# A change to a kernel

A Trainium2 kernel in raw Bass. Each change is traced through the code before it is run; then its result is given, and at the end why.

## The inputs

From the reference program:

~~~python
kernel_name = 'mk_flamingo_gated_d1_seqx_r2_88a314'
~~~

The reference program's inputs, by name, type and shape:

~~~text
x: float32 [4, 2048, 512]
ctx_1024: float32 [4, 128, 512]
g_xattn: float32 [1]
g_ffn: float32 [1]
L0_xattn_Wq: float32 [512, 512]
L0_xattn_bq: float32 [512]
L0_xattn_Wk: float32 [512, 512]
L0_xattn_bk: float32 [512]
L0_xattn_Wv: float32 [512, 512]
L0_xattn_bv: float32 [512]
L0_ffn_Wr: float32 [512, 8]
L0_ffn_br: float32 [8]
L0_ffn_W1: float32 [8, 512, 2048]
L0_ffn_b1: float32 [8, 2048]
L0_ffn_W2: float32 [8, 2048, 512]
L0_ffn_b2: float32 [8, 512]
~~~

## The kernel

This version passes the check below. Parts that the changes do not touch are left out, as marked.

~~~python
from contextlib import ExitStack
import concourse.bass as bass
from concourse import mybir
F32 = mybir.dt.float32
F32R = mybir.dt.float32r
U32 = mybir.dt.uint32
ALU = mybir.AluOpType
ACT = mybir.ActivationFunctionType
AX_X = mybir.AxisListType.X
P = 128
BATCH, SEQ, D = 4, 2048, 512
KEYS = 128
HIDDEN = 2048
EXPERTS = 8
KD = D // P
B32 = 32
NB = P // B32
ROWS = 512
TPB = ROWS // P
BLOCKS = BATCH * SEQ // ROWS
BPS = SEQ // ROWS
TILES = BLOCKS * TPB
TPS = SEQ // P
FC = HIDDEN // P
LEAD = BPS + 1
RING = 4
AHEAD = 3
EPS = 1e-5
NORM = float(D) ** -0.5
BIG = 3.0e38
K_NEWTON = 0.5 ** (1.0 / 3.0)
S_NEWTON = 3.0 * K_NEWTON * K_NEWTON
def gated_block(nc, x, ctx_in, g_xattn, g_ffn, wq, bq, wk, bk, wv, bv, wr, br, w1, b1, w2, b2, ident_in, rank_in, out):
    ctx = ExitStack()
    with ctx:
        def sb(name, shape, dt=F32):
            return ctx.enter_context(nc.sbuf_tensor(name, shape, dt))
        def sem(name):
            return ctx.enter_context(nc.semaphore(name))
        x2_dram = nc.dram_tensor("x2_dram", (TILES, P, D), F32, kind="Internal").ap()
        xn2T_dram = nc.dram_tensor("xn2T_dram", (TILES, P, D), F32, kind="Internal").ap()
# ... lines 42 to 79 left out
        tile_sum = sb("tile_sum", [P, D])
        blk_sums = sb("blk_sums", [P, NB, KD, BPS])
        stats = [sb(f"stats{n}", [P, 6]) for n in (1, 2)]
        mean_var = sb("mean_var", [P, 2, 2])
# ... lines 84 to 93 left out
        def in_w(at, n):
            per = (2 * D + 1) * FC
            flat = w_raw[:].rearrange("p f n -> p (f n)")
            assert (at + 1) * KD * D <= per
            return flat[:, at * KD * D:at * KD * D + KD * n].rearrange("p (k n) -> p k n", k=KD)
# ... lines 99 to 102 left out
        bank = [ctx.enter_context(nc.psum_tensor(f"bank{i}", [P, 512], F32)) for i in range(8)]
        out_bank = bank[0:4]
        h_bank = bank[4:6]
        BESIDE = dict(s=bank[6], pT=bank[6], o=bank[6], xnT=bank[7], router=bank[7])
        ALONE = dict(s=bank[6], pT=bank[5], o=bank[4], xnT=bank[7], router=bank[5])
# ... lines 108 to 126 left out
        tiles_summed = sem("tiles_summed")
        blk_done, seq_done, weighted_done, parts_done, router_mm, logits_done, top_done, reach_done, rank_done, expert_done = (
            sem(n) for n in ("blk_done", "seq_done", "weighted_done", "parts_done", "router_mm", "logits_done", "top_done", "reach_done", "rank_done", "expert_done"))
        w_loaded = [sem(f"w_loaded{f}") for f in range(FC)]
        b2_loaded = sem("b2_loaded")
# ... lines 132 to 136 left out
        def rows_of(w):
            return w.rearrange("(k p) n -> p k n", p=P)
        def loop(eng, lo, hi):
            return nc.Fori(lo, hi, engines=[eng.engine], hint_back_edge=True)
        def held(eng, v):
            return v if type(v) is int else eng.snap(eng.to_reg(v) if eng.engine == mybir.EngineType.SP else v)
        def wait(eng, s, v):
            if type(v) is not int or v > 0:
                eng.wait_ge(s, v)
        def sequence_of(eng, blk):
            return blk // BPS if type(blk) is int else nc.s_assert_within(eng.snap(blk >> 2), 0, BATCH - 1, skip_runtime_bounds_check_because="the loop ends at a fixed block")
        def parity(eng, blk):
            return at(blk % 2 if type(blk) is int else nc.s_assert_within(eng.snap(blk & 1), 0, 1, skip_runtime_bounds_check_because="the loop ends at a fixed block"), 1)
        def at(start, size):
            return slice(start, start + size) if type(start) is int else bass.ds(start, size)
        block = ctx.enter_context(nc.Block())
        @block.sync
        def _(sp):
            x2_blocks = x2_dram.rearrange("(s t) p n -> s p t n", t=TPB)
            xn2T_blocks = xn2T_dram.rearrange("(s t) (i r) (a kc) -> s a r (t i) kc", t=TPB, r=B32, a=NB)
            def load_x(m, q):
                sp.dma_start(x_ring[:, q, :], x[m, q]).then_inc(x_loaded[q], 16)
            def store_x2(m, q):
                n = held(sp, 4 * m + q + 1)
                wait(sp, x2_done, n)
                sp.dma_start(x2_dram[n - 1], x_ring[:, q, :]).then_inc(x2_stored[q], 16)
            def store_xn2T(m, q):
                n = held(sp, 4 * m + q + 1)
                wait(sp, xn2T_done, n)
                sp.dma_start(xn2T_dram[n - 1], xn2T_st[:, q % 2]).then_inc(xn2T_stored[q % 2], 16)
            def stores(m, q):
                first = type(m) is int and m == 0
                if q > 0:
                    store_x2(m, q - 1)
                elif not first:
                    store_x2(m - 1, 3)
                if q > 1:
                    store_xn2T(m, q - 2)
                elif not first:
                    store_xn2T(m - 1, q + 2)
            def load_ahead(m, q, last=False):
                if type(m) is int and m == 0 and q == 0:
                    load_x(m, 3)
                elif q == 0 or not last:
                    stored, normed = held(sp, 16 * (m + 1) if q else 16 * m), held(sp, 4 * m + q)
                    wait(sp, x2_stored[(q + 3) % 4], stored)
                    wait(sp, xn2_done, normed)
                    if q == 0:
                        load_x(m, 3)
                    else:
                        load_x(m + 1, q - 1)
            def load_ctx(b):
                wait(sp, ctxT_mm, held(sp, b))
                sp.dma_start(ctx_seq, ctx_in[b]).then_inc(ctx_loaded, 16)
            def load_chunks(e, f0, f1, used):
                for f in range(f0, f1):
                    if used is not None:
                        wait(sp, w_lo_done, held(sp, used + f + 1))
                    cols = slice(f * P, (f + 1) * P)
                    sp.dma_start(w_raw[:, f, 0:D].rearrange("p (k n) -> p k n", k=KD),
                                 w1[bass.ds(e, 1), :, cols].rearrange("e (k p) n -> p (e k) n", p=P)).then_inc(w_loaded[f], 16)
                    sp.dma_start(w_raw[:, f, D:2 * D], w2[bass.ds(e, 1), cols, :].rearrange("e p n -> p (e n)")).then_inc(w_loaded[f], 16)
                    with nc.allow_non_contiguous_dma(reason="one bias per partition"):
                        sp.dma_start(w_raw[:, f, 2 * D:2 * D + 1],
                                     b1[bass.ds(e, 1), cols].rearrange("e p -> p e")).then_inc(w_loaded[f], 16)
            def load_b2(e, used):
                if used is not None:
                    wait(sp, b2_added, held(sp, used))
                sp.dma_start(b2_cur[:], b2[bass.ds(e, 1), :].rearrange("e n -> (e n)").partition_broadcast(P)).then_inc(b2_loaded, 16)
            def chosen(m):
                wait(sp, expert_done, held(sp, m))
                return sp.value_load(expert[0:1, m:m + 1], min_val=0, max_val=EXPERTS - 1)
            def load_xn2T(s):
                stored, split = held(sp, 32 * s + 32), held(sp, KD * s)
                for par in range(2):
                    wait(sp, xn2T_stored[par], stored)
                wait(sp, xhi_done, split)
                wait(sp, xlo_done, split)
                for a in range(NB):
                    sp.dma_start(xn2T_raw[a * B32:(a + 1) * B32].rearrange("p t k c -> p t (k c)"),
                                 xn2T_blocks[s, a]).then_inc(xn2T_loaded, 16)
            def store_out(s):
                wait(sp, out_bank_free, held(sp, 4 * s + 8))
                sp.dma_start(out[s], x2_blk[:]).then_inc(out_stored, 16)
            def load_x2(s):
                stored, free = held(sp, 16 * s + 16), held(sp, 16 * s)
                for q in range(TPB):
                    wait(sp, x2_stored[q], stored)
                wait(sp, out_stored, free)
                sp.dma_start(x2_blk[:], x2_blocks[s]).then_inc(x2_loaded, 16)
            def ffn_block(s, att=True, last_att=False, switch=False, closing=False):
                if att:
                    stores(s + LEAD, 0)
                if closing:
                    store_x2(BLOCKS - 1, 3)
                    store_xn2T(BLOCKS - 1, 2)
                if not (type(s) is int and s == 0):
                    store_out(s - 1)
                if type(s) is not int or s < BLOCKS - 1:
                    load_xn2T(s + 1)
                load_x2(s)
                if att:
                    load_ahead(s + LEAD, 0, last_att)
                    stores(s + LEAD, 1)
                if closing:
                    store_xn2T(BLOCKS - 1, 3)
                if switch:
                    e = chosen(s + LEAD)
                    load_chunks(e, 0, 4, FC * s)
                if att:
                    load_ahead(s + LEAD, 1, last_att)
                for q in range(2, TPB):
                    if att:
                        stores(s + LEAD, q)
                    if switch:
                        load_chunks(e, 4 * q - 4, 4 * q, FC * s)
                    if att:
                        load_ahead(s + LEAD, q, last_att)
                if switch:
                    load_chunks(e, 12, 16, FC * s)
                    load_b2(e, 4 * s + 4)
# ... lines 258 to 304 left out
            ffn_block(0)
            with loop(sp, 1, 3) as s:
                ffn_block(s)
            ffn_block(3, switch=True)
            with loop(sp, 4, 7) as s:
                ffn_block(s)
            ffn_block(7, switch=True)
            with loop(sp, 8, 10) as s:
                ffn_block(s)
            ffn_block(10, last_att=True)
            ffn_block(11, att=False, switch=True, closing=True)
            with loop(sp, 12, 15) as s:
                ffn_block(s, att=False)
            ffn_block(15, att=False)
            store_out(15)
            sp.wait_ge(out_stored, 16 * BLOCKS)
            for q in range(4):
                sp.wait_ge(x2_stored[q], 16 * BLOCKS)
            for par in range(2):
                sp.wait_ge(xn2T_stored[par], 32 * BLOCKS)
        @block.tensor
        def _(pe):
            def mm(dst, lhsT, rhs, start, stop):
                return pe.matmul(dst, lhsT, rhs, start=start, stop=stop)
            def transpose_xn(n, bk, q=0, m=0):
                wait(pe, xn_done, n)
                if bk is BESIDE and q == 3:
                    wait(pe, logits_done, held(pe, m))
                for k in range(KD):
                    last = pe.transpose(bk["xnT"][:, k * P:(k + 1) * P], xn[:, k * P:(k + 1) * P], ident[:])
                last.then_inc(xnT_mm, 1)
            def scores(n, bk, b, q):
                wait(pe, xnT_done, n)
                if bk is BESIDE:
                    wait(pe, x2_done, held(pe, n - 1))
                if q == 0:
                    wait(pe, m_done, held(pe, b + 1))
                for k in range(KD):
                    last = mm(bk["s"][:, 0:KEYS], xnT[:, k, :], m_all[:, k, at(b * KEYS, KEYS)], k == 0, k == KD - 1)
                last.then_inc(s_mm, 1)
            def transpose_p(n, bk, q, m):
                wait(pe, p_done, n)
                if bk is ALONE and q == 2:
                    wait(pe, logits_done, held(pe, m))
                pe.transpose(bk["pT"][:, 0:P], probs[:], ident[:]).then_inc(pT_mm, 1)
            def attend(n, bk, b, q):
                wait(pe, pT_done, n)
                if bk is ALONE:
                    wait(pe, x2_done, held(pe, n - 1))
                if q == 0:
                    wait(pe, v_done, held(pe, b + 1))
                mm(bk["o"][:], pT[:], v_all[:, at(b, 1), :].rearrange("p o n -> p (o n)"), True, True).then_inc(o_mm, 1)
            def router(m, bk):
                wait(pe, parts_done, held(pe, m))
                mm(bk["router"][0:1, 0:EXPERTS], ones[:], score_parts[:], True, True).then_inc(router_mm, 1)
            def slot_parts(m, q, bk):
                o_bk = BESIDE if type(m) is int and m == LEAD - 1 and q == TPB - 1 else bk
                n = held(pe, 4 * m + q + 1)
                b = sequence_of(pe, m)
                def part0():
                    transpose_xn(n, bk, q, m)
                def part1():
                    scores(n, bk, b, q)
                def part2():
                    transpose_p(n, bk, q, m)
                    if bk is BESIDE and q == 2:
                        router(m, bk)
                def part3():
                    attend(n, o_bk, b, q)
                return part0, part1, part2, part3
            def ctx_transpose(b):
                wait(pe, ctx_loaded, held(pe, 16 * b + 16))
                wait(pe, v_done, held(pe, b))
                for k in range(KD):
                    last = pe.transpose(bank[0][:, k * P:(k + 1) * P], ctx_seq[:, k * P:(k + 1) * P], ident[:])
                last.then_inc(ctxT_mm, 1)
            def keys_part(b, h0, h1):
                if h0 == 0:
                    wait(pe, ctxT_done, held(pe, b + 1))
                    wait(pe, cb_done, held(pe, b))
                for h in range(h0, h1):
                    for k in range(KD):
                        last = mm(bank[1][:, h * P:(h + 1) * P], wk_sb[:, k, h * P:(h + 1) * P], ctxT[:, k, :], k == 0, k == KD - 1)
                if h1 == KD:
                    last.then_inc(k_mm, 1)
            def values_part(b, k0, k1):
                for k in range(k0, k1):
                    last = mm(bank[0][:], ctxT[:, k, :], wv_sb[:, k, :], k == 0, k == KD - 1)
                if k1 == KD:
                    last.then_inc(v_mm, 1)
            def folded_part(b, d0, d1):
                if d0 == 0:
                    wait(pe, k_done, held(pe, b + 1))
                    wait(pe, m_done, held(pe, b))
                for d in range(d0, d1):
                    for h in range(KD):
                        last = mm(bank[2][:, d * P:(d + 1) * P], wqT[:, h, d * P:(d + 1) * P], kT[:, h, :], h == 0, h == KD - 1)
                if d1 == KD:
                    last.then_inc(m_mm, 1)
            def bias_scores(b):
                for h in range(KD):
                    last = mm(bank[1][:, 0:KEYS], bqb[:, h, :], kT[:, h, :], h == 0, h == KD - 1)
                last.then_inc(cb_mm, 1)
            def first_half(b):
                return ([lambda: ctx_transpose(b)] + [lambda h=h: keys_part(b, h, h + 1) for h in range(KD)]
                        + [lambda k=k: values_part(b, k, k + 1) for k in (0, 1)])
            def second_half(b):
                return ([lambda k=k: values_part(b, k, k + 1) for k in (2, 3)]
                        + [lambda d=d: folded_part(b, d, d + 1) for d in range(KD)] + [lambda: bias_scores(b)])
            def keep_clock():
                for _ in range(KD):
                    mm(bank[2][:, 0:P], ident[:], ident[:], True, True)
            def attention_block(m, fill):
                for q in range(TPB):
                    _, part1, part2, part3 = slot_parts(m, q, ALONE)
                    before_scores, after_scores, after_output = fill[q]
                    for piece in before_scores:
                        piece()
                    part1()
                    for piece in after_scores:
                        piece()
                    part2()
                    if not (type(m) is int and m == LEAD - 1 and q == TPB - 1):
                        transpose_xn(held(pe, 4 * m + q + 2), ALONE)
                    part3()
                    if q == 1 and not (type(m) is int and m == 0):
                        router(m, ALONE)
                    for piece in after_output:
                        piece()
            def ffn_up(c, f, xs):
                wait(pe, w_lo_done, held(pe, c + 1))
                wait(pe, h_bank_free, held(pe, c + 1))
                dst, slot = h_bank[f % 2][:], f % RING
                for k in range(KD):
                    hi = w_hi[:, slot, k * P:(k + 1) * P]
                    lo = w_lo[:, slot, k * P:(k + 1) * P]
                    mm(dst, hi, xn2T_hi[:, xs, k, :].rearrange("p o n -> p (o n)"), k == 0, False)
                    mm(dst, hi, xn2T_lo[:, xs, k, :].rearrange("p o n -> p (o n)"), False, False)
                    last = mm(dst, lo, xn2T_hi[:, xs, k, :].rearrange("p o n -> p (o n)"), False, k == KD - 1)
                last.then_inc(h_mm, 1)
            def ffn_down(c, f):
                slot = f % RING
                whi, wlo = w_hi[:, slot, D:2 * D], w_lo[:, slot, D:2 * D]
                n = held(pe, c + 1)
                wait(pe, h_hi_done, n)
                for t in range(TPB):
                    if f == 0:
                        wait(pe, out_bank_free, held(pe, 4 * (c // FC) + t + 1 if type(c) is int else (c >> 2) + t + 1))
                    cols = slice(t * P, (t + 1) * P)
                    mm(out_bank[t][:], h_hi[:, f % 2, cols], whi, f == 0, False)
                    mm(out_bank[t][:], h_hi[:, f % 2, cols], wlo, False, False)
                wait(pe, h_lo_done, n)
                for t in range(TPB):
# ... lines 458 to 461 left out
            def ffn_block(s, att=True, closing=False):
                xs = parity(pe, s)
                wait(pe, xlo_done, held(pe, KD * s + KD))
                for f in range(FC):
                    c = FC * s + f
                    if att and f % 4 == 0:
                        parts = slot_parts(s + LEAD, f // 4, BESIDE)
                    ffn_up(c, f, xs)
                    if f > 0:
                        ffn_down(c - 1, f - 1)
                    if att:
                        parts[f % 4]()
                    if closing and f == 9:
                        router(BLOCKS, BESIDE)
                ffn_down(FC * s + FC - 1, FC - 1)
            def warm_up(n):
                for _ in range(n):
                    mm(bank[7][:, 0:P], probs[:], probs[:], True, True)
# ... lines 480 to 500 left out
            bias_scores(0)
            transpose_xn(1, ALONE)
            values_part(0, 2, KD)
            u = first_half(1)
# ... lines 505 to 526 left out
        def _(act):
            A = nc.scalar.activation
            def ln_v_of(r):
                wait(act, mv_done, r)
                A(ln_v[:], mean_var[:, :, 1], ACT.Ln, bias=eps_c[:]).then_inc(lnv_done, 1)
            def inverse_roots(r):
                wait(act, lnv_done, r)
                A(y_k[:], ln_v[:], ACT.Exp, bias=lnk_c[:], scale=-0.5).then_inc(yk_done, 1)
                wait(act, yk_done, r)
                A(y_sq[:], y_k[:], ACT.Square).then_inc(ysq_done, 1)
            def exp_scores(n):
                wait(act, s_read, n)
                A(probs[:], neg_s[:], ACT.Exp, bias=neg_max[:], scale=-1.0, accum_out=p_sum[:]).then_inc(p_done, 1)
            def copy_pT(n, bk):
                wait(act, pT_mm, n)
                wait(act, o_mm, held(act, n - 1))
                A(pT[:], bk["pT"][:, 0:P], ACT.Copy).then_inc(pT_done, 1)
            def copy_xnT(n, bk):
                wait(act, xnT_mm, n)
                wait(act, s_mm, held(act, n - 1))
                A(xnT[:].rearrange("p k n -> p (k n)"), bk["xnT"][:], ACT.Copy).then_inc(xnT_done, 1)
            def slot_parts(m, q, bk):
                n = held(act, 4 * m + q + 1)
                def part0():
                    copy_xnT(n, bk)
                def part1():
                    r = held(act, n + 1)
                    ln_v_of(r)
                    if bk is BESIDE:
                        exp_scores(n)
                    inverse_roots(r)
                    if bk is ALONE:
                        exp_scores(n)
                def part2():
                    copy_pT(n, bk)
                return part0, part1, part2
            def copy_ctxT(b):
                wait(act, ctxT_mm, held(act, b + 1))
                A(ctxT.rearrange("p k n -> p (k n)"), bank[0][:], ACT.Copy).then_inc(ctxT_done, 1)
            def copy_folded(b):
                wait(act, m_mm, held(act, b + 1))
                A(m_all[:, :, at(b * KEYS, KEYS)], bank[2][:].rearrange("p (k n) -> p k n", k=KD), ACT.Copy).then_inc(m_done, 1)
            def copy_bias(b):
                wait(act, cb_mm, held(act, b + 1))
                A(cb_all[:, at(b * KEYS, KEYS)], bank[1][:, 0:KEYS], ACT.Copy).then_inc(cb_done, 1)
            def split_hi(c, f, b):
                wait(act, w_loaded[f], held(act, 48 * b + 48))
                wait(act, w_slot_free, held(act, c + 1))
                A(w_hi[:, f % RING, :], w_raw[:, f, 0:2 * D], ACT.Copy).then_inc(w_hi_done, 1)
            def split_xn2T(s, k):
                if k == 0:
                    wait(act, xn2T_loaded, held(act, 64 * s + 64))
                par = parity(act, s)
                A(xn2T_hi[:, par, k, :].rearrange("p o (t n) -> p (o t) n", n=B32), xn2T_raw[:, :, k, :], ACT.Copy).then_inc(xhi_done, 1)
            def hidden(c, f):
                n = held(act, c + 1)
                wait(act, h_mm, n)
                A(h_hi[:, f % 2, :], h_bank[f % 2][:], ACT.Relu, bias=b1_cur[:, f:f + 1], scale=-1.0).then_inc(h_hi_done, 1)
                A(h_full[:, f % 2, :], h_bank[f % 2][:], ACT.Relu, bias=b1_cur[:, f:f + 1], scale=-1.0).then_inc(h_bank_free, 1)
            def ffn_block(s, att=True, last=False, closing=False):
                b = sequence_of(act, s)
                b_next = None if last else sequence_of(act, s + 1)
                for f in range(FC):
                    c = FC * s + f
                    if att and f % 4 == 0:
                        parts = slot_parts(s + LEAD, f // 4, BESIDE)
                    hidden(c, f)
                    if att and f % 4 < 3:
                        parts[f % 4]()
                    if closing and f == 1:
                        ln_v_of(TILES + 2)
                        inverse_roots(TILES + 2)
                    if f + AHEAD < FC:
                        split_hi(c + AHEAD, f + AHEAD, b)
                    elif not last:
                        split_hi(c + AHEAD, f + AHEAD - FC, b_next)
                    if not last and f >= 8 and f % 2 == 0:
                        split_xn2T(s + 1, (f - 8) // 2)
            copy_ctxT(0)
            for h in (0, 2):
                act.wait_ge(wqT_mm, h + 1)
                A(wqT[:, h, :], bank[3 + h][:], ACT.Copy).then_inc(wqT_act, 1)
            act.wait_ge(small_in, 16 * 3)
            A(gates[:], gates[:], ACT.Tanh).then_inc(gates_done, 1)
            nc.scalar.preload_act_table_set("natural_log_exp_and_others")
            act.wait_ge(consts_done, 3)
            ln_v_of(1)
            inverse_roots(1)
            copy_folded(0)
            copy_bias(0)
            def attention_block(m, ctxT_at=None, folded_at=None, last=False):
                for q in range(TPB):
                    part0, part1, part2 = slot_parts(m, q, ALONE)
                    part0()
                    if q == ctxT_at:
                        copy_ctxT(m + 1)
                    part1()
                    part2()
                    if q == folded_at:
                        copy_folded(m)
                        copy_bias(m)
                    if last and q in (1, 2):
                        split_xn2T(0, 2 * q - 2)
                        split_xn2T(0, 2 * q - 1)
            attention_block(0, ctxT_at=0)
            with loop(act, 1, BATCH - 1) as m:
                attention_block(m, ctxT_at=2, folded_at=1)
            attention_block(BATCH - 1, folded_at=3)
            attention_block(LEAD - 1, last=True)
            split_hi(0, 0, 0)
            for f in range(1, AHEAD):
                split_hi(f, f, 0)
            with loop(act, 0, BLOCKS - LEAD) as s:
                ffn_block(s)
            ffn_block(BLOCKS - LEAD, att=False, closing=True)
            with loop(act, BLOCKS - LEAD + 1, BLOCKS - 1) as s:
                ffn_block(s, att=False)
            ffn_block(BLOCKS - 1, att=False, last=True)
        @block.vector
        def _(dve):
            V = nc.vector
            def ln_stats(n, w, src):
                V.bn_stats(stats[w][:], src).then_inc(st_done[w], 1)
            def ln_aggregate(w, last):
                agg = V.bn_aggr(mean_var[:, w, :], stats[w][:])
                if last:
                    agg.then_inc(mv_done, 1)
            def ln_rstd(r):
                wait(dve, ysq_done, r)
                V.scalar_tensor_tensor(out=newton[:], in0=mean_var[:, :, 1], scalar=EPS, in1=y_sq[:],
                                       op0=ALU.add, op1=ALU.mult).then_inc(newton_done, 1)
                wait(dve, newton_done, r)
                V.scalar_tensor_tensor(out=neg_rstd[:], in0=newton[:], scalar=S_NEWTON, in1=y_k[:],
                                       op0=ALU.subtract, op1=ALU.mult).then_inc(rstd_done, 1)
                wait(dve, rstd_done, r)
            def ln_apply(w, src, dst, done):
                V.tensor_scalar(dst, src, mean_var[:, w, 0:1], neg_rstd[:, w:w + 1], ALU.subtract, ALU.mult).then_inc(done, 1)
            def output(n, q, bk):
                wait(dve, coef_done, n)
                wait(dve, o_mm, n)
                V.scalar_tensor_tensor(out=x_ring[:, q, :], in0=bk["o"][:], scalar=coef[:], in1=x_ring[:, q, :],
                                       op0=ALU.mult, op1=ALU.add).then_inc(x2_done, 1)
                wait(dve, x2_done, n)
                ln_stats(n, 1, x_ring[:, q, :])
            def slot_parts(m, q, bk, last_tile=False):
                first = type(m) is int and m == 0 and q == 0
                n = held(dve, 4 * m + q + 1)
                b = sequence_of(dve, m)
                keys = at(b * KEYS, KEYS)
                next_q, prev_q = (q + 1) % 4, (q + 3) % 4
                def part0():
                    if not last_tile:
                        wait(dve, x_loaded[next_q], held(dve, 16 * (m + 1) if q < 3 else 16 * (m + 2)))
                        ln_stats(held(dve, n + 1), 0, x_ring[:, next_q, :])
                    if bk is BESIDE and q == 2:
                        score_terms(m)
                    if not first:
                        output(held(dve, n - 1), prev_q, bk)
                    if bk is ALONE and q == 2 and not (type(m) is int and m == 0):
                        choose_expert(m, bk)
                def part1():
                    if not first:
                        wait(dve, st_done[1], held(dve, n - 1))
                    if not last_tile:
                        wait(dve, st_done[0], held(dve, n + 1))
                    if q == 0:
                        wait(dve, cb_done, held(dve, b + 1))
                    wait(dve, p_done, held(dve, n - 1))
                    wait(dve, s_mm, n)
                    V.tensor_tensor(neg_s[:], bk["s"][:, 0:KEYS], cb_all[:, keys], ALU.subtract).then_inc(negs_done, 1)
                    if not first:
                        ln_aggregate(1, last_tile)
                    if not last_tile:
                        ln_aggregate(0, True)
                    wait(dve, negs_done, n)
                    V.tensor_reduce(neg_max[:], neg_s[:], AX_X, ALU.min).then_inc(s_read, 1)
                    if bk is ALONE and q == 1 and not (type(m) is int and m == 0):
                        score_terms(m)
                def normed_x2():
                    if not first:
                        wait(dve, xn2T_done, held(dve, n - 2))
                        ln_apply(1, x_ring[:, prev_q, :], xn2[:], xn2_done)
                def part2():
                    ln_rstd(held(dve, n + 1))
                    if bk is BESIDE:
                        normed_x2()
                    if not last_tile:
                        wait(dve, xnT_mm, n)
                        ln_apply(0, x_ring[:, next_q, :], xn[:], xn_done)
                    if bk is ALONE:
                        normed_x2()
                    wait(dve, p_done, n)
                    V.reciprocal(p_inv[:], p_sum[:]).then_inc(pinv_done, 1)
                    wait(dve, pinv_done, n)
                    V.tensor_scalar(coef[:], p_inv[:], gate_x[:], NORM, ALU.mult, ALU.mult).then_inc(coef_done, 1)
                    if bk is BESIDE and q == 2:
                        choose_expert(m, bk)
                def part3():
                    if not first:
                        if q > 0:
                            transpose_xn2(held(dve, n - 1), q - 1, m)
                        else:
                            transpose_xn2(held(dve, n - 1), 3, m - 1)
                return part0, part1, part2, part3
            def add_bk(b):
                wait(dve, k_mm, held(dve, b + 1))
                V.tensor_tensor(kT, bank[1][:].rearrange("p (k n) -> p k n", k=KD),
                                bk_sb[:].rearrange("p (k o) -> p k o", o=1).to_broadcast([P, KD, P]), ALU.add).then_inc(k_done, 1)
            def add_bv(b):
                wait(dve, v_mm, held(dve, b + 1))
                V.tensor_tensor(v_all[:, at(b, 1), :].rearrange("p o n -> p (o n)"), bank[0][:], bv_sb, ALU.add).then_inc(v_done, 1)
            def attention_block(m, bk_after=None, bv_after=None):
                for q in range(TPB):
                    for part in slot_parts(m, q, ALONE):
                        part()
                    if q == bv_after:
                        add_bv(m)
                    if q == bk_after:
                        add_bk(m + 1)
            def transpose_xn2(n, q, m):
                wait(dve, xn2T_stored[q % 2], held(dve, 32 * m + 16 * (q // 2)))
                wait(dve, tiles_summed, held(dve, 3 * m + (-1, 0, 1, 1)[q]))
                wait(dve, xn2_done, n)
                V.transpose(xn2T_st[:, q % 2].bitcast(U32), xn2[:].rearrange("p (k a c) -> p a k c", k=KD, a=NB).bitcast(U32)).then_inc(xn2T_done, 1)
            def score_terms(m):
                mv = held(dve, m)
                in_seq = (m - 1) % BPS if type(m) is int else nc.s_assert_within(dve.snap((m + (BPS - 1)) & (BPS - 1)), 0, BPS - 1, skip_runtime_bounds_check_because="the loop ends at a fixed block")
                wait(dve, tiles_summed, held(dve, 3 * m))
                V.reduce_sum(blk_sums[:, :, :, at(in_seq, 1)].rearrange("p a k o -> p (a k) o"),
                             tile_sum[:].rearrange("p (g c) -> p g c", c=B32), AX_X).then_inc(blk_done, 1)
                wait(dve, blk_done, mv)
                V.reduce_sum(seq_sums[:].rearrange("p a k -> p (a k)"), blk_sums[:].rearrange("p a k b -> p (a k) b"), AX_X).then_inc(seq_done, 1)
                wait(dve, seq_done, mv)
                V.tensor_tensor(weighted[:].rearrange("p e (a k) -> p e a k", a=NB), wr_sb[:].rearrange("p k a e -> p e a k"),
                                seq_sums[:].rearrange("p (o a) k -> p o a k", o=1).to_broadcast([P, EXPERTS, NB, KD]),
                                ALU.mult).then_inc(weighted_done, 1)
                wait(dve, weighted_done, mv)
                V.reduce_sum(score_parts[:], weighted[:], AX_X).then_inc(parts_done, 1)
            def choose_expert(m, bk):
                mv = held(dve, m)
                wait(dve, router_mm, mv)
                V.scalar_tensor_tensor(out=logits[:], in0=bk["router"][0:1, 0:EXPERTS], scalar=-1.0 / SEQ, in1=br_sb[:],
                                       op0=ALU.mult, op1=ALU.add).then_inc(logits_done, 1)
                wait(dve, logits_done, mv)
                V.reduce_max(top[:], logits[:], AX_X).then_inc(top_done, 1)
                wait(dve, top_done, mv)
                V.scalar_tensor_tensor(out=reach[:], in0=logits[:], scalar=top[:], in1=rank_down[:],
                                       op0=ALU.is_ge, op1=ALU.mult).then_inc(reach_done, 1)
                wait(dve, reach_done, mv)
                V.reduce_max(best_rank[:], reach[:], AX_X).then_inc(rank_done, 1)
                wait(dve, rank_done, mv)
                V.tensor_scalar(expert[:, at(m, 1)], best_rank[:], -1.0, float(EXPERTS), ALU.mult, ALU.add).then_inc(expert_done, 1)
            def hidden_lo(c, f):
                wait(dve, h_bank_free, held(dve, c + 3))
                V.tensor_tensor(h_lo[:, f % 2, :], h_full[:, f % 2, :], h_hi[:, f % 2, :].bitcast(F32),
                                ALU.subtract).then_inc(h_lo_done, 1)
            def split_xn2T(s, k):
                wait(dve, xhi_done, held(dve, KD * s + k + 1))
                par = parity(dve, s)
                V.tensor_tensor(xn2T_lo[:, par, k, :].rearrange("p o (t n) -> p (o t) n", n=B32), xn2T_raw[:, :, k, :],
                                xn2T_hi[:, par, k, :].rearrange("p o (t n) -> p (o t) n", n=B32).bitcast(F32),
                                ALU.subtract).then_inc(xlo_done, 1)
            def add_b2(s, t):
                if t == 0:
                    wait(dve, x2_loaded, held(dve, 16 * s + 16))
                    wait(dve, b2_loaded, held(dve, 16 * (s // BPS + 1) if type(s) is int else 16 * ((s >> 2) + 1)))
                V.scalar_tensor_tensor(out=x2_blk[:, t, :], in0=b2_cur[:], scalar=gate_f[:], in1=x2_blk[:, t, :],
                                       op0=ALU.mult, op1=ALU.add).then_inc(b2_added, 1)
            def finish(s, t):
                if t < TPB - 1:
                    wait(dve, out_mm, held(dve, (TPB - 1) * s + t + 1))
                else:
                    wait(dve, w_slot_free, held(dve, RING + FC * s + FC))
                V.scalar_tensor_tensor(out=x2_blk[:, t, :], in0=out_bank[t][:], scalar=gate_f[:], in1=x2_blk[:, t, :],
                                       op0=ALU.mult, op1=ALU.add).then_inc(out_bank_free, 1)
            def ffn_block(s, att=True, last_att=False, last=False, closing=False):
                for f in range(FC):
                    c = FC * s + f
                    if att and f % 4 == 0:
                        parts = slot_parts(s + LEAD, f // 4, BESIDE, last_att and f == 12)
                    hidden_lo(c, f)
                    if att:
                        parts[f % 4]()
                    if closing and f == 0:
                        output(TILES, 3, BESIDE)
                    if closing and f == 1:
                        wait(dve, st_done[1], TILES)
                        ln_aggregate(1, True)
                    if closing and f == 3:
                        wait(dve, xn2T_done, TILES - 1)
                        ln_rstd(TILES + 2)
                        ln_apply(1, x_ring[:, 3, :], xn2[:], xn2_done)
                        transpose_xn2(TILES, 3, BLOCKS - 1)
                    if closing and f == 8:
                        score_terms(BLOCKS)
                    if closing and f == 9:
                        choose_expert(BLOCKS, BESIDE)
                    if not last and f >= 8 and f % 2 == 0:
                        split_xn2T(s + 1, (f - 8) // 2)
                    if f >= 8 and f % 2 == 1:
                        add_b2(s, (f - 9) // 2)
                wait(dve, b2_added, held(dve, TPB * s + TPB))
                for t in range(TPB):
                    finish(s, t)
            V.memset(probs[:], 0.0).then_inc(warm_done, 1)
            V.memset(eps_c[:], EPS).then_inc(consts_done, 1)
            V.memset(lnk_c[:], LN_K).then_inc(consts_done, 1)
            V.memset(blk_sums[:], 0.0)
            V.memset(ones[:], 1.0)
            V.memset(mean_var[:], 1.0).then_inc(consts_done, 1)
            dve.wait_ge(consts_done, 3)
            dve.wait_ge(x_loaded[0], 16)
            ln_stats(1, 0, x_ring[:, 0, :])
            dve.wait_ge(st_done[0], 1)
            ln_aggregate(0, True)
            dve.wait_ge(bk_in, 16)
            add_bk(0)
            for h in (1, 3):
                dve.wait_ge(wqT_mm, h + 1)
                V.tensor_copy(wqT[:, h, :], bank[3 + h][:]).then_inc(wqT_dve, 1)
            dve.wait_ge(bq_in, 16)
            V.tensor_copy(bqb, bq_sb[:].rearrange("p (k o) -> p k o", o=1).to_broadcast([P, KD, P])).then_inc(consts_done, 1)
# ... lines 849 to 856 left out
            attention_block(0, bk_after=3)
            with loop(dve, 1, BATCH - 1) as m:
                attention_block(m, bk_after=3, bv_after=0)
            attention_block(BATCH - 1, bv_after=0)
            attention_block(LEAD - 1)
            with loop(dve, 0, BLOCKS - LEAD - 1) as s:
                ffn_block(s)
            ffn_block(BLOCKS - LEAD - 1, last_att=True)
            ffn_block(BLOCKS - LEAD, att=False, closing=True)
            with loop(dve, BLOCKS - LEAD + 1, BLOCKS - 1) as s:
                ffn_block(s, att=False)
            ffn_block(BLOCKS - 1, att=False, last=True)
        @block.gpsimd
        def _(pool):
            def add_tile(m, q):
                total, stage = tile_sum[:], xn2T_st[:].rearrange("p o a k c -> p o (a k c)")
                if q == 1 and not (type(m) is int and m == 0):
                    wait(pool, blk_done, held(pool, m))
                if q > 1:
                    wait(pool, tiles_summed, held(pool, 3 * m + q - 1))
                wait(pool, xn2T_done, held(pool, 4 * m + q + 1))
                nc.gpsimd.tensor_tensor(total, stage[:, 0] if q == 1 else total, stage[:, q % 2], ALU.add).then_inc(tiles_summed, 1)
            for q in range(1, TPB):
                add_tile(0, q)
            with loop(pool, 1, LEAD - 1) as m:
                for q in range(1, TPB):
                    add_tile(m, q)
            add_tile(LEAD - 1, 1)
            for k in range(KD):
                pool.wait_ge(xhi_done, k + 1)
                nc.gpsimd.tensor_tensor(xn2T_lo[:, 0, k, :].rearrange("p (t n) -> p t n", n=B32), xn2T_raw[:, :, k, :],
                                        xn2T_hi[:, 0, k, :].rearrange("p (t n) -> p t n", n=B32).bitcast(F32),
                                        ALU.subtract).then_inc(xlo_done, 1)
            def ffn_block(s, end_before=True, begin=True):
                for f in range(FC):
                    wait(pool, w_hi_done, held(pool, FC * s + f + 1))
                    nc.gpsimd.tensor_tensor(w_lo[:, f % RING, :], w_raw[:, f, 0:2 * D],
                                            w_hi[:, f % RING, :].bitcast(F32), ALU.subtract)
                    nc.gpsimd.tensor_copy(b1_cur[:, f:f + 1], w_raw[:, f, 2 * D:2 * D + 1]).then_inc(w_lo_done, 1)
                    if end_before and f in (2, 5):
                        add_tile(s + LEAD - 1, 2 if f == 2 else 3)
                    if begin and f == 14:
                        add_tile(s + LEAD, 1)
            with loop(pool, 0, BLOCKS - LEAD) as s:
                ffn_block(s)
            ffn_block(BLOCKS - LEAD, begin=False)
            with loop(pool, BLOCKS - LEAD + 1, BLOCKS) as s:
                ffn_block(s, end_before=False, begin=False)
LN_K = -0.23104906018664842
_INS = ["x", "ctx_1024", "g_xattn", "g_ffn", "L0_xattn_Wq", "L0_xattn_bq", "L0_xattn_Wk", "L0_xattn_bk",
        "L0_xattn_Wv", "L0_xattn_bv", "L0_ffn_Wr", "L0_ffn_br", "L0_ffn_W1", "L0_ffn_b1", "L0_ffn_W2", "L0_ffn_b2"]
def kernel(**inputs):
    import numpy as np
    import concourse.bacc as bacc
    from concourse.bass_utils import run_bass_kernel_spmd
    nc = bacc.Bacc("TRN2", target_bir_lowering=False, num_devices=1)
    arrays, args = {}, []
    for name in _INS:
        a = np.ascontiguousarray(inputs[name])
        if name == "x":
            a = a.reshape(BLOCKS, TPB, P, D)
        arrays[f"in_{name}"] = a
        args.append(nc.dram_tensor(f"in_{name}", a.shape, mybir.dt.from_np(a.dtype), kind="ExternalInput").ap())
    arrays["identity"] = np.eye(P, dtype=np.float32)
    args.append(nc.dram_tensor("identity", (P, P), F32, kind="ExternalInput").ap())
    arrays["rank_down"] = np.arange(EXPERTS, 0, -1, dtype=np.float32)[None, :]
    args.append(nc.dram_tensor("rank_down", (1, EXPERTS), F32, kind="ExternalInput").ap())
    out = nc.dram_tensor("out", (BLOCKS, TPB, P, D), F32, kind="ExternalOutput").ap()
# ... lines 925 to 928 left out
~~~

## The check

Each version is built for the chip and then run in the instruction-level simulator with its race detector on. The run must end, and the outputs must be finite and agree with the reference within bounds. A version can fail by a data race, a semaphore race, a deadlock, NaN or inf, wrong values, a read of memory that it has not written, or a refusal by the build. The simulator fills memory that was never written with NaN and refuses most reads of bytes that still belong to an earlier tile.

## Change 1, to the kernel above

~~~diff
--- before.py
+++ after.py
@@ -204,7 +204,7 @@
                     wait(sp, b2_added, held(sp, used))
                 sp.dma_start(b2_cur[:], b2[bass.ds(e, 1), :].rearrange("e n -> (e n)").partition_broadcast(P)).then_inc(b2_loaded, 16)
             def chosen(m):
-                wait(sp, expert_done, held(sp, m))
+                wait(sp, expert_done, held(sp, m - (BPS - 1)))
                 return sp.value_load(expert[0:1, m:m + 1], min_val=0, max_val=EXPERTS - 1)
             def load_xn2T(s):
                 stored, split = held(sp, 32 * s + 32), held(sp, KD * s)
@@ -344,8 +344,8 @@
                 last.then_inc(s_mm, 1)
             def transpose_p(n, bk, q, m):
                 wait(pe, p_done, n)
-                if bk is ALONE and q == 2:
-                    wait(pe, logits_done, held(pe, m))
+                if bk is ALONE and q == 2 and type(m) is int and m == LEAD - 1:
+                    wait(pe, logits_done, 1)
                 pe.transpose(bk["pT"][:, 0:P], probs[:], ident[:]).then_inc(pT_mm, 1)
             def attend(n, bk, b, q):
                 wait(pe, pT_done, n)
@@ -355,7 +355,9 @@
                     wait(pe, v_done, held(pe, b + 1))
                 mm(bk["o"][:], pT[:], v_all[:, at(b, 1), :].rearrange("p o n -> p (o n)"), True, True).then_inc(o_mm, 1)
             def router(m, bk):
-                wait(pe, parts_done, held(pe, m))
+                turn = m - (BPS - 1)
+                wait(pe, logits_done, turn - 1 if type(turn) is int else held(pe, turn - 1))
+                wait(pe, parts_done, held(pe, turn))
                 mm(bk["router"][0:1, 0:EXPERTS], ones[:], score_parts[:], True, True).then_inc(router_mm, 1)
             def slot_parts(m, q, bk):
                 o_bk = BESIDE if type(m) is int and m == LEAD - 1 and q == TPB - 1 else bk
@@ -427,7 +429,7 @@
                     if not (type(m) is int and m == LEAD - 1 and q == TPB - 1):
                         transpose_xn(held(pe, 4 * m + q + 2), ALONE)
                     part3()
-                    if q == 1 and not (type(m) is int and m == 0):
+                    if q == 1 and type(m) is int and m == LEAD - 1:
                         router(m, ALONE)
                     for piece in after_output:
                         piece()
@@ -620,20 +622,21 @@
                     part0()
                     if q == ctxT_at:
                         copy_ctxT(m + 1)
+                    if last and q in (1, 2):
+                        split_xn2T(0, 2 * q - 2)
+                        split_xn2T(0, 2 * q - 1)
+                    if last and q == 3:
+                        split_hi(0, 0, 0)
                     part1()
                     part2()
                     if q == folded_at:
                         copy_folded(m)
                         copy_bias(m)
-                    if last and q in (1, 2):
-                        split_xn2T(0, 2 * q - 2)
-                        split_xn2T(0, 2 * q - 1)
             attention_block(0, ctxT_at=0)
             with loop(act, 1, BATCH - 1) as m:
                 attention_block(m, ctxT_at=2, folded_at=1)
             attention_block(BATCH - 1, folded_at=3)
             attention_block(LEAD - 1, last=True)
-            split_hi(0, 0, 0)
             for f in range(1, AHEAD):
                 split_hi(f, f, 0)
             with loop(act, 0, BLOCKS - LEAD) as s:
@@ -679,10 +682,11 @@
                         wait(dve, x_loaded[next_q], held(dve, 16 * (m + 1) if q < 3 else 16 * (m + 2)))
                         ln_stats(held(dve, n + 1), 0, x_ring[:, next_q, :])
                     if bk is BESIDE and q == 2:
+                        block_sum(m)
                         score_terms(m)
                     if not first:
                         output(held(dve, n - 1), prev_q, bk)
-                    if bk is ALONE and q == 2 and not (type(m) is int and m == 0):
+                    if bk is ALONE and q == 2 and type(m) is int and m == LEAD - 1:
                         choose_expert(m, bk)
                 def part1():
                     if not first:
@@ -701,6 +705,8 @@
                     wait(dve, negs_done, n)
                     V.tensor_reduce(neg_max[:], neg_s[:], AX_X, ALU.min).then_inc(s_read, 1)
                     if bk is ALONE and q == 1 and not (type(m) is int and m == 0):
+                        block_sum(m)
+                    if bk is ALONE and q == 1 and type(m) is int and m == LEAD - 1:
                         score_terms(m)
                 def normed_x2():
                     if not first:
@@ -748,13 +754,14 @@
                 wait(dve, tiles_summed, held(dve, 3 * m + (-1, 0, 1, 1)[q]))
                 wait(dve, xn2_done, n)
                 V.transpose(xn2T_st[:, q % 2].bitcast(U32), xn2[:].rearrange("p (k a c) -> p a k c", k=KD, a=NB).bitcast(U32)).then_inc(xn2T_done, 1)
-            def score_terms(m):
-                mv = held(dve, m)
+            def block_sum(m):
                 in_seq = (m - 1) % BPS if type(m) is int else nc.s_assert_within(dve.snap((m + (BPS - 1)) & (BPS - 1)), 0, BPS - 1, skip_runtime_bounds_check_because="the loop ends at a fixed block")
                 wait(dve, tiles_summed, held(dve, 3 * m))
                 V.reduce_sum(blk_sums[:, :, :, at(in_seq, 1)].rearrange("p a k o -> p (a k) o"),
                              tile_sum[:].rearrange("p (g c) -> p g c", c=B32), AX_X).then_inc(blk_done, 1)
-                wait(dve, blk_done, mv)
+            def score_terms(m):
+                mv = held(dve, m - (BPS - 1))
+                wait(dve, blk_done, held(dve, m))
                 V.reduce_sum(seq_sums[:].rearrange("p a k -> p (a k)"), blk_sums[:].rearrange("p a k b -> p (a k) b"), AX_X).then_inc(seq_done, 1)
                 wait(dve, seq_done, mv)
                 V.tensor_tensor(weighted[:].rearrange("p e (a k) -> p e a k", a=NB), wr_sb[:].rearrange("p k a e -> p e a k"),
@@ -763,7 +770,7 @@
                 wait(dve, weighted_done, mv)
                 V.reduce_sum(score_parts[:], weighted[:], AX_X).then_inc(parts_done, 1)
             def choose_expert(m, bk):
-                mv = held(dve, m)
+                mv = held(dve, m - (BPS - 1))
                 wait(dve, router_mm, mv)
                 V.scalar_tensor_tensor(out=logits[:], in0=bk["router"][0:1, 0:EXPERTS], scalar=-1.0 / SEQ, in1=br_sb[:],
                                        op0=ALU.mult, op1=ALU.add).then_inc(logits_done, 1)
@@ -818,6 +825,7 @@
                         ln_apply(1, x_ring[:, 3, :], xn2[:], xn2_done)
                         transpose_xn2(TILES, 3, BLOCKS - 1)
                     if closing and f == 8:
+                        block_sum(BLOCKS)
                         score_terms(BLOCKS)
                     if closing and f == 9:
                         choose_expert(BLOCKS, BESIDE)
@@ -881,12 +889,12 @@
             with loop(pool, 1, LEAD - 1) as m:
                 for q in range(1, TPB):
                     add_tile(m, q)
-            add_tile(LEAD - 1, 1)
             for k in range(KD):
                 pool.wait_ge(xhi_done, k + 1)
                 nc.gpsimd.tensor_tensor(xn2T_lo[:, 0, k, :].rearrange("p (t n) -> p t n", n=B32), xn2T_raw[:, :, k, :],
                                         xn2T_hi[:, 0, k, :].rearrange("p (t n) -> p t n", n=B32).bitcast(F32),
                                         ALU.subtract).then_inc(xlo_done, 1)
+            add_tile(LEAD - 1, 1)
             def ffn_block(s, end_before=True, begin=True):
                 for f in range(FC):
                     wait(pool, w_hi_done, held(pool, FC * s + f + 1))
~~~

### Trace

**Step 1. The diff in order.**
- `chosen`: the threshold on `expert_done` goes from m to m - 3 (BPS = 4). It then reads `expert[0:1, m:m+1]`.
- `transpose_p`: the wait on `logits_done` remains only for ALONE, q = 2, m = LEAD - 1 = 4, with value 1 (bank 5).
- `router`: adds a wait on `logits_done` for turn - 1 and waits `parts_done` for turn, with turn = m - 3.
- PE `attention_block`: `router` runs only for m = 4.
- ACT `attention_block`: `split_xn2T(0, ...)` moves before `part1`, and `split_hi(0, 0, 0)` moves into q = 3 of the last attention block.
- DVE `slot_parts`: `block_sum` is called for m ≥ 1 in ALONE and for all of BESIDE. `score_terms` and `choose_expert` in ALONE run only for m = 4.
- `score_terms` is divided into `block_sum` and `score_terms`; `mv` becomes m - 3 there and in `choose_expert`. The closing block calls both halves.
- Pool: `add_tile(LEAD - 1, 1)` moves after the four `xn2T_lo` splits.

**Step 2. New counts of the router chain.** The constants are BLOCKS = 16, BPS = 4, LEAD = 5. `choose_expert` runs at m = 4 (ALONE, q = 2), then at m = 5 to 15 in BESIDE, then at 16 in closing. That is 13 runs. Run m raises `router_mm`'s consumer chain, `logits_done` and `expert_done` to m - 3: 1 at m = 4, 2 at m = 5, 5 at m = 8, 13 at m = 16. `score_terms` runs at the same m, so `parts_done` also reaches m - 3, and `router` asks for that turn. `chosen(8)` at s = 3 asks `expert_done` for 5, which is run m = 8 and writes column 8. These agree.

**Step 3. Does `blk_done` keep its old count?** `block_sum` runs at ALONE q = 1 for m = 1, 2, 3, 4, then in BESIDE for 5 to 15, and once for 16. So `blk_done` equals m after block m's sum. `score_terms` waits `held(dve, m)`, and Pool's `wait(pool, blk_done, held(pool, m))` is met at the same places. The first `score_terms(4)` reads `blk_sums` with columns 0 to 3 filled by m = 1 to 4. Closed.

**Step 4. `score_parts` and bank 5 in the fourth block.** Could `score_terms(5)` overwrite `score_parts` while router 4 reads it? `choose_expert(4)` first executes `wait(dve, router_mm, mv)` with mv = 1 on the same engine, so the matmul is complete before then. In bank 5, router 4 follows `attend` of q = 1, which waited `pT_done`, so ACT's copy of `pT` is over. `transpose_p` at q = 2 waits `logits_done` 1, which DVE raises after reading the bank. Closed. With no router at m = 1 to 3, the removed ALONE waits there had nothing to guard.

**Step 5. Every remaining reader of `logits_done`.** The counter is now offset by 3, so every threshold on it must be offset too. The printed waits on it are:
- `transpose_p`: value 1, adjusted.
- `router`: turn - 1, adjusted.
- `choose_expert`: `wait(dve, logits_done, mv)`, adjusted through `mv`.
- `transpose_xn`: `if bk is BESIDE and q == 3:` followed by `wait(pe, logits_done, held(pe, m))`. No hunk touches this line.

The question is whether that m can be met. PE's `part0` calls `transpose_xn(n, bk, q, m)` with the block's real m. In `ffn_block(s)` the parts come from `slot_parts(s + LEAD, f // 4, BESIDE)`. The first trip has s = 0, so m = 5, and at f = 12 q is 3. PE then waits for `logits_done` ≥ 5.

**Step 6. How high can `logits_done` go at that moment?** PE has issued router 4 after q = 1 of the last attention block, and router 5 at s = 0, f = 10 (`part2`, q = 2). DVE's `choose_expert(4)` gives 1 and `choose_expert(5)`, at f = 10 of its own s = 0, gives 2. The next increment is in `choose_expert(6)`, which begins with `wait(dve, router_mm, mv)`, mv = 3. The third `router_mm` comes from `router(6, BESIDE)`, which PE issues at s = 1, f = 10, after the wait of step 5 in its own stream. No other printed instruction increments `logits_done`. The value stops at 2 against a threshold of 5.

PE therefore stays at s = 0, f = 12. DVE's `part1` for n = 24 waits `s_mm`, which PE never reaches, and ACT waits `xnT_mm` for the same tile. SP and Pool run dry behind them. This cycle does not depend on timing.

**Step 7. Could something fail earlier, in the moved ACT work?** `split_hi(0, 0, 0)` at m = 4, q = 3 now stands before `exp_scores`, waiting `w_loaded[0]` 48 and `w_slot_free` 1. Expert 4 is chosen by DVE at q = 2 `part0`, before this point. SP's load order and the first `w_slot_free` increments are in left-out lines. If either depends on ACT's q = 3 `part1`, the result would be another hang, earlier; that cannot be read here. The names aliased into `w_raw` are left out too.

**Step 8. The Pool move.** `add_tile(4, 1)` now follows four waits on `xhi_done`. DVE needs `tiles_summed` 13 only in `transpose_xn2` for q = 2 of block 4, run in slot q = 3 `part3`. ACT raises `xhi_done` to 4 at q = 2 before its `part1`, so Pool gets there without needing the later transpose. `add_tile(4, 1)` reads the q = 0 and q = 1 stages; transposes at q = 2 wait 13 and hold the stage buffer until it is read. Closed.

**Step 9. Operand legality.** The moved instructions keep their engines and operands. `turn` is an expression on the loop register, passed through `held` like earlier ones. Nothing new for the build is seen.

**Step 10. Weighing.** The single certain fault is the unadjusted wait in `transpose_xn`: threshold 5 with at most 2 increments available, on the first FFN block. The hidden placement risk in step 7 points to a hang as well. No race or uninitialised read was found in the printed lines. The forecast is that the run stops with PE waiting on `logits_done`.

Verdict before the run: it deadlocks (chance of passing: 3 in 100).

### Result

The version deadlocked.

~~~text
DeadlockException: Deadlock detected!
simulate(): machine quiescent with 15 timeline(s) still parked — deadlock:
  Core 0: ACT waits for PE, PE waits for DVE, DVE waits for ACT.
  The program has branches, so an instruction said to be still to come may never run.
  Core 0: ACT is stuck at I-5010 (EventSemaphore, just before kernel.py:549): xnT_mm (Sem145) is 23 and must be >= 24. PE I-2926 (Matmult, kernel.py:334) adds 1 on each pass of its loop, and PE is stuck in that loop at I-3392; 3 more instructions would add to it.
  Core 0: PE is stuck at I-3392 (Matmult, kernel.py:334): logits_done (Sem165) is 2 and must be >= 5. DVE I-6343 (TensorScalarPtr, kernel.py:775) adds 1 on each pass of its loop, and DVE is stuck in that loop at I-7701; 2 more instructions would add to it.
  Core 0: DVE is stuck at I-7701 (FusedRegOps, just bef
~~~

## Trying a fix

Step 5 found it, and step 6 the count: PE I-3392 needs `logits_done` 5 and has 2, so ACT lacks `xnT_mm` 24. The DVE line is cut. The threshold must be m - 3, the value raised by `choose_expert(m)`. No other printed wait keeps the old offset.

~~~diff
--- before.py
+++ after.py
@@ -330,5 +330,5 @@
                 wait(pe, xn_done, n)
                 if bk is BESIDE and q == 3:
-                    wait(pe, logits_done, held(pe, m))
+                    wait(pe, logits_done, held(pe, m - (BPS - 1)))
                 for k in range(KD):
                     last = pe.transpose(bk["xnT"][:, k * P:(k + 1) * P], xn[:, k * P:(k + 1) * P], ident[:])
~~~

For m = 5 the threshold becomes 2, which DVE reaches after reading `bank[7]`; every later block keeps that match up to m = 15 with 12. The wait still protects the router result from the next transpose. The other counts agree, with `chosen` asking for 1, 5, 9 and 13 if its first call, likely in left-out lines, is for block 4. The remaining risk is a race or a stall after the first FFN block that the deadlock hid, which seems small. Chance of passing: 90 in 100.

The patched version passed the check.

The pass confirms the forecast: the deadlock is gone, and no race or later stall that it might have hidden appeared; the patched version was not run on a chip. The patch cures the fault, because `choose_expert(m)` raises `logits_done` to exactly m - 3, and it gives up no overlap and no part of the change. That the first `chosen` call is for block 4 was a guess at left-out lines, and the patch does not rest on it.

## Why change 1 failed

A wait can be met only by increments that do not themselves need something the waiting engine issues later. That rule follows from the code: `router(6, BESIDE)` stands behind the blocked wait in PE's own stream. The Trainium skill's hang page lists unsatisfiable semaphore waits as a cause of hangs, so a chip would hang too (not run).

Before the change, `choose_expert` ran once for every block from m = 1, so `logits_done` equalled m and the threshold m was exact.

The trace in hindsight. The forecast was right, by the real cause: step 5 found the unshifted wait, and step 6 the shortage of increments.

Step 6 is false in "DVE's `part1` for n = 24 waits `s_mm`": that part comes at f = 13. By the printed code DVE is held before it, at f = 12, in `split_xn2T(s + 1, 2)`, which waits for `xhi_done` 7. ACT has raised 6 and issues the next split only after the `copy_xnT` that blocks it. The message agrees: "DVE waits for ACT".

Step 8 is false in "only in `transpose_xn2` for q = 2": q = 3 of block 4 also waits 13, since the list ends in 1, 1. Its closure still stands.

Step 7 rested on left-out lines. The failing run settles it: ACT went past the moved `split_hi` and stopped later, and the patched version ran to its end with the moved ACT work in place.

To carry over. When a change alters how often or in which blocks a semaphore's producer runs, list every wait on that semaphore, on all engines and in code outside the diff, and compare its threshold, on every trip, with the count that can be reached without anything the waiting engine issues later.
